# A change to a kernel

A Trainium2 kernel in raw Bass. Each change is traced through the code before it is run; then its result is given, and at the end why.

## The inputs

From the reference program:

~~~python
kernel_name = 'mk_adaln_d1_jaxref_r8_660649'
_drawn_inputs = setup_inputs
def setup_inputs(seed: int=0):
    np.random.seed(seed)
    _w = jnp.asarray
    def _L0_attn_setup():
        import jax, jax.numpy as jnp
        import numpy as np
        B, L, C = (4, 128, 128)
        H = 8
        D = C // H
        MAX_SAMPLES = 32
        HALF_S = MAX_SAMPLES // 2
        S = 2 * HALF_S + 1
        K = 64
        MAX_FREQ = 16.0
        MIN_FREQ = 1.0
        def _silu(v):
            return v * jax.nn.sigmoid(v)
        key = jax.random.key(seed)
        ks = jax.random.split(key, 6)
        x = jax.random.normal(ks[0], (B, L, C), dtype=jnp.float32)
        wave_w = jax.random.normal(ks[1], (2 * H, C), dtype=jnp.float32) * 0.02
        wave_b = jnp.zeros((2 * H,), dtype=jnp.float32)
        kernel_w = jax.random.normal(ks[2], (H * K, C), dtype=jnp.float32) * (0.1 / np.sqrt(C))
        kernel_b = jnp.zeros((H * K,), dtype=jnp.float32)
        out_w = jax.random.normal(ks[3], (C, C), dtype=jnp.float32) * (0.1 / np.sqrt(C))
        return {'x': x, 'wave_w': wave_w, 'wave_b': wave_b, 'kernel_w': kernel_w, 'kernel_b': kernel_b, 'out_w': out_w}
    _L0_attn_in = _L0_attn_setup()
    def _L0_ffn_setup():
        import jax, jax.numpy as jnp
        import numpy as np
        TOP_K = 2
        key = jax.random.key(seed)
        ks = jax.random.split(key, 5)
        B, S, H, E = (2, 128, 128, 8)
        return {'hidden_states': jax.random.normal(ks[0], (B, S, H), dtype=jnp.float32), 'router_w': jax.random.normal(ks[1], (E, H), dtype=jnp.float32) * 0.02, 'router_b': jax.random.normal(ks[2], (E,), dtype=jnp.float32) * 0.02, 'expert_w': jax.random.normal(ks[3], (E, H, H), dtype=jnp.float32) * 0.02, 'expert_b': jax.random.normal(ks[4], (E, H), dtype=jnp.float32) * 0.02}
    _L0_ffn_in = _L0_ffn_setup()
    _L0_c = _w((lambda *s: np.random.randn(*s).astype(np.float32) * 0.05)(16, 128))
    _L0_wmod = _w((lambda *s: np.random.randn(*s).astype(np.float32) * 0.05)(128, 6 * 128) * 128 ** (-0.5))
    _d = {'L0_attn_x': _L0_attn_in['x'], 'L0_attn_wave_w': _L0_attn_in['wave_w'], 'L0_attn_wave_b': _L0_attn_in['wave_b'], 'L0_attn_kernel_w': _L0_attn_in['kernel_w'], 'L0_attn_kernel_b': _L0_attn_in['kernel_b'], 'L0_attn_out_w': _L0_attn_in['out_w'], 'L0_ffn_router_w': _L0_ffn_in['router_w'], 'L0_ffn_router_b': _L0_ffn_in['router_b'], 'L0_ffn_expert_w': _L0_ffn_in['expert_w'], 'L0_ffn_expert_b': _L0_ffn_in['expert_b'], 'L0_c': _L0_c, 'L0_wmod': _L0_wmod}
    _x0 = _d['L0_attn_x']
    _d['L0_attn_x'] = jax.random.normal(jax.random.fold_in(jax.random.key(seed), 1), (16, 256, 128), dtype=_x0.dtype)
    del _x0
    return _d
def setup_inputs(seed=0):
    import zlib
    import numpy as np
    out = dict(_drawn_inputs(seed))
    spreads = {'L0_attn_wave_b': (0.0, 0.8), 'L0_attn_kernel_b': (0.0, 0.8)}
    factors = {'L0_attn_wave_w': 8.0,
     'L0_attn_kernel_w': 8.0,
     'L0_attn_out_w': 8.0,
     'L0_ffn_router_b': 2.758,
     'L0_ffn_expert_b': 8.0}
    for name, (base, spread) in spreads.items():
        noise = np.random.default_rng([zlib.crc32(name.encode()), seed]).standard_normal(out[name].shape)
        drawn = base * np.exp(spread * noise) if base else spread * noise
        out[name] = jnp.asarray(drawn.astype(out[name].dtype))
    for name, factor in factors.items():
        out[name] = (out[name] * factor).astype(out[name].dtype)
    return out
~~~

## The kernel

This version passes the check below. Parts that the changes do not touch are left out, as marked.

~~~python
from contextlib import ExitStack
import numpy as np
import concourse.bass as bass
from concourse import mybir
ALU = mybir.AluOpType
ACT = mybir.ActivationFunctionType
AX = mybir.AxisListType
F32 = mybir.dt.float32
BF16 = mybir.dt.bfloat16
F16 = mybir.dt.float16
P = 128
B, L, C = 16, 256, 128
LT = L // P
H, D = 8, 16
S, HALF = 33, 16
NK = 3
G = -(-L // NK)
LP = NK * G
Q = NK * S
BLK = 6
NB = -(-L // BLK)
NP = 3
PH = NP * H
# ... lines 24 to 33 left out
CHUNKS = [(g, min(g + PER, G)) for g in range(0, G, PER)]
NC = len(CHUNKS)
NW = H * S
def constants():
    q = np.arange(Q)
    k, s = q // S, q % S - HALF
    g = np.arange(G)
    c = {}
# ... lines 42 to 48 stand in the diff
        st[0:H, kk, :] = (k == kk) * s * FREQ_T / H
        st[32:40, kk, :] = (k == kk) * PHASE / H
    c["spread"] = st.reshape(40, NK * Q)
    v = np.zeros((40, 2), np.float32)
# ... lines 53 to 74 left out
def build(nc, t):
    ctx = ExitStack()
    with ctx:
        def sb(name, shape, dt=F32):
            return ctx.enter_context(nc.sbuf_tensor(name, shape, dt))
        def bank(name):
            return ctx.enter_context(nc.psum_tensor(name, [P, 512], F32))
        def sem(name):
# ... lines 83 to 90 stand in the diff
        tscale = sb("tscale", [40, 1])
# ... lines 92 to 97 left out
        kbl = sb("kbl", [NP, NW]); kbr = sb("kbr", [NP, NW]); kbs = sb("kbs", [NP, NP, NW], BF16)
# ... lines 99 to 130 left out
        h = sb("h", [P, LT, C]); hT = sb("hT", [P, LP])
        wv = sb("wv", [40, L])
        ft = sb("ft", [40, LP])
# ... lines 134 to 143 stand in the diff
        clip = sb("clip", [P, LT, NX])
        clipT = [sb(f"clipT{i}", [P, L]) for i in range(2)]
# ... lines 146 to 152 stand in the diff
        aoT = sb("aoT", [P, L])
        y = sb("y", [P, LT, C]); yg = sb("yg", [P, LT, C]); x2 = sb("x2", [P, LT, C])
        st2 = sb("st2", [P, LT, 6]); mv2 = sb("mv2", [P, LT, 2]); rs2 = sb("rs2", [P, LT]); ve2 = sb("ve2", [P, LT])
        xn2 = sb("xn2", [P, LT, C]); xm2 = sb("xm2", [P, LT, C]); h2 = sb("h2", [P, LT, C])
# ... lines 157 to 162 left out
        moe = sb("moe", [P, LT, C])
        ob = [sb(f"ob{i}", [P, LT, C]) for i in range(2)]
        pw = [bank("pw0"), bank("pw1")]
        pp = [bank("pp0"), bank("pp1")]
        pk = bank("pk")
        pz = bank("pz")
        pf = bank("pf")
# ... lines 170 to 181 left out
        s_out = [sem(f"s_out{i}") for i in range(2)]
        v_cast = sem("v_cast")
        v_ln1 = sem("v_ln1")
        s_var1 = sem("s_var1"); s_rstd1 = sem("s_rstd1")
        s_var2 = sem("s_var2"); s_rstd2 = sem("s_rstd2")
        s_xn1 = sem("s_xn1"); p_xm1 = sem("p_xm1")
        s_h = sem("s_h")
        s_hs = sem("s_hs")
# ... lines 190 to 197 left out
        a_c = sem("a_c"); s_c = sem("s_c"); s_cTp = sem("s_cTp"); s_cT = sem("s_cT")
        v_sel = sem("v_sel"); s_sel = sem("s_sel")
        s_zp = sem("s_zp"); s_w = sem("s_w")
        p_split = sem("p_split")
        s_wm = sem("s_wm")
        s_wlp = sem("s_wlp"); s_wl = sem("s_wl")
        v_kap = sem("v_kap"); s_kap = sem("s_kap"); s_prod = sem("s_prod"); s_clip = sem("s_clip")
        s_clTp = sem("s_clTp"); s_clT = sem("s_clT")
        s_pp = sem("s_pp"); s_pick = sem("s_pick")
        s_pw = sem("s_pw"); s_A = sem("s_A"); s_attn = sem("s_attn")
        s_aoT = sem("s_aoT")
# ... lines 209 to 211 left out
        s_mTp = sem("s_mTp"); s_mT = sem("s_mT"); s_mb = sem("s_mb"); s_hm = sem("s_hm")
        s_moe = sem("s_moe"); v_out = sem("v_out"); s_ob = sem("s_ob")
        block = ctx.enter_context(nc.Block())
        class Steps:
            def __init__(self, eng, semaphore, per, b):
                self.eng, self.sem, self.per, self.b, self.k = eng, semaphore, per, b, 0
# ... lines 218 to 221 left out
            def wait(self):
                self.eng.wait_ge(self.sem, self.b * self.per + self.k)
# ... lines 224 to 229 stand in the diff
            return hs[par][:, :, :].rearrange("p (x a) (q d) -> p x (a q) d", a=2, q=2)[:, :, 0:4:3, :]
# ... lines 231 to 245 stand in the diff
        def _(sp):
# ... lines 247 to 253 stand in the diff
                              (kwl[:, :].rearrange("p (h s) -> p h s", h=H), "kwT"), (kbl[:, :], "kbl"), (mrow[:, :], "mrow"),
# ... lines 255 to 258 left out
                if name == "rb":
                    src = src.rearrange("(a e) -> a e", a=1).to_broadcast([P, E])
                if name == "kbl":
                    src = src.to_broadcast([NP, NW])
# ... lines 263 to 272 stand in the diff
            sp.dma_start(kwz[:, :, (NK - 1) * S:NK * S], t["kwT"]).then_inc(s_wts, 16)
            for k in range(NK):
                sp.dma_start(kb[k * S:(k + 1) * S, :], t["kb"]).then_inc(s_wts, 16)
            sp.dma_start(wvT[:, 0:H], t["wvT"][:, 0:H]).then_inc(s_wts, 16)
            sp.dma_start(wvT[:, 32:40], t["wvT"][:, H:2 * H]).then_inc(s_wts, 16)
            sp.dma_start(wvb[0:H, :], t["wvb"][0:H, :]).then_inc(s_wts, 16)
            sp.dma_start(wvb[32:40, :], t["wvb"][H:2 * H, :]).then_inc(s_wts, 16)
# ... lines 280 to 313 stand in the diff
        @block.gpsimd
        def _(pool):
# ... lines 316 to 330 left out
            nc.gpsimd.tensor_copy(esel[:, :], esel32[:, :]).then_inc(s_esel, 1)
# ... lines 332 to 345 stand in the diff
                for i in range(LT):
                    ins = nc.gpsimd.tensor_tensor(
                        h_of(par)[:, i * H // 2:(i + 1) * H // 2],
                        xm1[:, i, :].rearrange("p (j a d) -> p j a d", a=2, d=D),
                        mf[par][:, 0, :].rearrange("p (j a d) -> p j a d", a=2, d=D), ALU.add)
                ins.then_inc(s_hs, 1)
            def front_dist(b):
                pool.wait_ge(a_cb, b + 1)
                if not first(b):
                    pool.wait_ge(s_cTp, b)
                nc.gpsimd.tensor_tensor(cc_[:, :, :], cb_[:, :, :],
                                        mrow[:, :].rearrange("p (a l) -> p a l", a=1).to_broadcast([P, LT, L]),
                                        ALU.subtract).then_inc(p_cc, 1)
            def front_split(b):
                pool.wait_ge(s_w, H * (b + 1))
                if not first(b):
                    pool.wait_ge(s_wm, b)
                st = Steps(pool, p_split, SPLIT, b)
                def part(n, src):
                    st.did(nc.gpsimd.tensor_tensor(
                        wp[:, :, n * H:(n + 1) * H], src[:, :, :],
                        zero[0:Q, :].rearrange("p (a b) -> p a b", b=1).to_broadcast([Q, G, H]), ALU.add))
                part(0, w)
                st.wait()
                st.did(nc.gpsimd.tensor_tensor(wr[:, :, :], w[:, :, :], wp[:, :, 0:H], ALU.subtract))
                st.wait()
                part(1, wr)
                st.wait()
                st.did(nc.gpsimd.tensor_tensor(wp[:, :, 2 * H:3 * H], wr[:, :, :], wp[:, :, H:2 * H], ALU.subtract))
            def front_prod(b):
                pool.wait_ge(s_kap, b + 1)
                pool.wait_ge(s_wl, 2 * b + 2)
                if not first(b):
                    pool.wait_ge(s_clip, b)
                for i in range(LT):
                    wrow = wl[:, i, :].rearrange("p (h s) -> p h s", s=S)
                    nc.gpsimd.tensor_tensor(pl[:, i * H:(i + 1) * H, :], wrow[:, :, 0:LOW],
                                            kl[:, i:i + 1, :].to_broadcast([P, H, LOW]), ALU.mult)
# ... lines 384 to 402 stand in the diff
            def prologue():
# ... lines 404 to 406 left out
                nc.scalar.activation(mod[:, 0:512], pw[0][0:B, :], ACT.Copy).then_inc(s_modc, 1)
# ... lines 408 to 417 stand in the diff
                    act.wait_ge(s_pw, 8 * b)
# ... lines 419 to 425 stand in the diff
                act.wait_ge(s_hTp, b + 1)
                nc.scalar.activation(hT[:, 0:L], pf[:, 0:L], ACT.Copy).then_inc(s_hT, 1)
            def front_wave(b):
                act.wait_ge(s_wvp, b + 1)
# ... lines 430 to 436 stand in the diff
                act.wait_ge(s_zp, 2 * b + half + 1)
                if half == 0 and not first(b):
                    act.wait_ge(p_split, SPLIT * b)
                for j in range(4):
                    hh = 4 * half + j
                    nc.scalar.activation(w[:, :, hh], pz[0:Q, j * G:(j + 1) * G], ACT.Silu,
                                         bias=kb[:, hh:hh + 1]).then_inc(s_w, 1)
            def front_wl(b, i):
# ... lines 445 to 447 left out
                nc.scalar.activation(wl[:, i, :], (pf, pa)[i][:, 0:NW], ACT.Silu).then_inc(s_wl, 1)
# ... lines 449 to 464 left out
                nc.scalar.activation(cc_[:, :, :], cc_[:, :, :], ACT.Relu, bias=1.0, scale=-1.0).then_inc(s_c, 1)
# ... lines 466 to 512 stand in the diff
            def prologue():
                nc.vector.memset(pick[:, :, :], 0.0).then_inc(v_cast, 1)
                nc.vector.memset(one[:, :], 1.0).then_inc(v_cast, 1)
# ... lines 516 to 519 left out
                nc.vector.tensor_scalar(gsign[:, :, :], gates, 0.0, 2.0, ALU.is_ge, ALU.mult).then_inc(s_gate, 1)
                nc.vector.tensor_scalar(scales, scales, 1.0, None, ALU.add).then_inc(s_mod, 1)
                dve.wait_ge(s_gate, 1)
                nc.vector.scalar_tensor_tensor(gabs[:, :, :], gates, -1.0, gates, ALU.mult, ALU.max).then_inc(s_gate, 1)
                dve.wait_ge(s_gate, 2)
                nc.vector.tensor_scalar(gabs[:, :, :], gabs[:, :, :], 0.25, None, ALU.max).then_inc(s_mod, 1)
                dve.wait_ge(s_mod, 2)
# ... lines 527 to 545 stand in the diff
                for i in range(LT):
# ... lines 547 to 556 left out
                for i in range(LT):
# ... lines 558 to 564 stand in the diff
                     xn1).then_inc(s_xn1, 1)
            def front_pos(b, par):
                dve.wait_ge(s_posp, b + 1)
                nc.vector.tensor_tensor(pos[:, :], pf[0:Q, 0:G], posc[:, :], ALU.add).then_inc(s_pos, 1)
# ... lines 569 to 575 left out
                nc.vector.scalar_tensor_tensor(nlf[:, :], lp[:, :], -1.0, invf[:, :], ALU.mult, ALU.mult).then_inc(s_lin, 1)
                nc.vector.tensor_tensor(hclip[par][0:NX, :], pf[0:NX, 384:384 + C], own[:, :], ALU.mult).then_inc(s_hc, 1)
            def front_round(b):
# ... lines 579 to 582 left out
                nc.vector.tensor_scalar(ca_[:, :, :], cb_[:, :, :], ROUND, ROUND, ALU.add, ALU.subtract).then_inc(s_rnd, 1)
            def front_kappa(b):
# ... lines 585 to 587 left out
                for i in range(LT):
                    ins = nc.vector.tensor_scalar(posl[:, i, :], srow[:, :], fp[:, i, 0:1], lp[:, i:i + 1], ALU.mult, ALU.add)
                st.did(ins)
                st.wait()
                st.did(nc.vector.tensor_scalar(kl[:, :, :], posl[:, :, 0:LOW], 0.0, -1.0, ALU.min, ALU.max))
# ... lines 593 to 602 stand in the diff
                st.did(nc.vector.tensor_tensor(
# ... lines 604 to 620 stand in the diff
                    dve.wait_ge(s_clTp, b)
# ... lines 622 to 628 stand in the diff
                        dve.wait_ge(s_attn, b)
                for m in range(LT):
# ... lines 631 to 638 stand in the diff
                row = lambda j: mk[par][:, j:j + 1, :].to_broadcast([P, LT, C])
                st = Steps(dve, v_ln2, LN2_STEPS, b)
                st.did(nc.vector.tensor_tensor(yg[:, :, :], y[:, :, :], row(0), ALU.mult))
                st.wait()
                st.did(nc.vector.tensor_tensor(x2[:, :, :], yg[:, :, :], xk[par][:, :, :], ALU.add))
                st.wait()
                st.did(norm(b, st, s_var2, s_rstd2, ve2, x2, st2, mv2, rs2, xn2))
                st.wait()
# ... lines 647 to 658 stand in the diff
                for i in range(LT):
                    ins = nc.vector.max(top[:, i, :], lg[:, i, :])
                st.did(ins)
                st.wait()
                hold()
                for i in range(LT):
                    ins = nc.vector.max_index(topi[:, i, :], top[:, i, :], lg[:, i, :])
                st.did(ins)
                st.wait()
                st.did(nc.vector.tensor_copy(topf[:, :, :], topi[:, :, :]))
                st.wait()
                for i in range(LT):
                    ins = nc.vector.tensor_scalar(top1[:, i, :], erow[:, :], topf[:, i, 0:1], None, ALU.is_equal)
                st.did(ins)
                st.wait()
                if not first(b):
                    dve.wait_ge(s_mTp, b)
                for i in range(LT):
# ... lines 677 to 683 stand in the diff
                    h2T[:, :].rearrange("p (a l) -> p a l", a=1).to_broadcast([P, 2, L]), ALU.mult).then_inc(s_hm, 1)
            def back_out(b, hb, par):
# ... lines 686 to 722 stand in the diff
            mm = nc.tensor.matmul
            def prologue():
                pe.wait_ge(s_silc, 1)
                mm(pw[0][0:B, :], scT[:, :], wmod[:, 0:512], start=True, stop=True)
                mm(pw[1][0:B, 0:256], scT[:, :], wmod[:, 512:768], start=True, stop=True).then_inc(s_modp, 1)
                pe.wait_ge(s_const, 16 * (N_CONST - 1))
# ... lines 729 to 737 stand in the diff
                    pe.wait_ge(s_wm, b + 1)
# ... lines 739 to 746 stand in the diff
                    pe.wait_ge(s_pick, NC * b + NC)
                for m in range(LT):
                    n = 2 * hp + m
                    if n >= 2 or not first(b):
                        pe.wait_ge(s_A, 8 * b + n - 1)
                    for part in range(NP):
                        x0 = part * H + 2 * hp
# ... lines 754 to 762 stand in the diff
                    for a in range(2):
                        for j in range(H // 2):
                            hh = 2 * j + a
                            mm(pa[32 * j:32 * j + 32, 0:L], hs[par][:, m * H + hh, :], A[:, m, hh, :],
                               start=(m == 0 and a == 0), stop=False)
                for j in range(H // 2):
                    ins = mm(pa[32 * j:32 * j + 32, 0:L], hclip[par][:, 32 * j:32 * j + 32], clipT[par][:, :],
                             start=False, stop=True)
                ins.then_inc(s_attn, 1)
            def front_hT(b):
                pe.wait_ge(s_h, b + 1)
                if not first(b):
                    pe.wait_ge(s_cT, b)
# ... lines 776 to 778 left out
            def front_wave(b):
                pe.wait_ge(s_hT, b + 1)
                mm(pf[0:40, L:2 * L], wvT[:, :], hT[:, 0:L], start=True, stop=True).then_inc(s_wvp, 1)
            def front_pos(b):
# ... lines 783 to 787 left out
                for i in range(LT):
                    ins = mm(pf[0:NX, 384:384 + C], ends[:, i, :], h[:, i, :],
                             start=(i == 0), stop=(i == LT - 1))
                ins.then_inc(s_posp, 1)
# ... lines 792 to 799 stand in the diff
                        ins = mm(pz[0:Q, j * G:(j + 1) * G], kwz[:, 4 * half + j, lo:lo + Q],
                                 hT[:, k * G:(k + 1) * G], start=(k == 0), stop=(k == NK - 1))
                ins.then_inc(s_zp, 1)
            def front_rows(b, i):
# ... lines 804 to 811 stand in the diff
            def front_clT(b):
# ... lines 813 to 817 left out
            def front_cT(b):
                pe.wait_ge(s_c, b + 1)
                pe.wait_ge(s_wl, 2 * b + 1)
                for m in range(LT):
                    for i in range(LT):
# ... lines 823 to 851 stand in the diff
                else:
                    pe.wait_ge(s_hm, 4 * b + n)
                for j in range(2):
                    e = 2 * n + j
                    ins = mm(pk[:, j * L:(j + 1) * L], esel[:, e * P:(e + 1) * P], mkTb[:, :], start=True, stop=True)
                ins.then_inc(s_mb, 1)
# ... lines 858 to 910 stand in the diff
    import concourse.bacc as bacc
    from concourse.bass_utils import run_bass_kernel_spmd
    a = lambda x: np.ascontiguousarray(np.asarray(x))
    K = L0_attn_kernel_w.shape[0] // H
# ... lines 915 to 939 left out
~~~

## The check

Each version is built for the chip and then run in the instruction-level simulator with its race detector on. The run must end, and the outputs must be finite and agree with the reference within bounds. A version can fail by a data race, a semaphore race, a deadlock, NaN or inf, wrong values, a read of memory that it has not written, or a refusal by the build. The simulator fills memory that was never written with NaN and refuses most reads of bytes that still belong to an earlier tile.

## Change 1, to the kernel above

~~~diff
--- before.py
+++ after.py
@@ -42,7 +42,7 @@
     c["ident"] = np.eye(P, dtype=np.float32)
     ctr = np.repeat((BLK * np.arange(NB) + (BLK - 1) / 2 - MIDDLE) / (2 * REACH), G)
     c["ctr"] = np.broadcast_to(ctr, (Q, NB * G)).astype(np.float16)
-    c["kmask"] = np.repeat((k[:, None] == np.arange(NK)[None, :]).astype(np.float32), PH, axis=1)
+    c["kmask"] = (k[:, None] == np.arange(NK)[None, :]).astype(np.float32)
     c["posc"] = (G * k[:, None] + g[None, :] + FREQ_MID * s[:, None]).astype(np.float32)
     st = np.zeros((40, NK, Q), np.float32)
     for kk in range(NK):
@@ -83,8 +83,7 @@
             return ctx.enter_context(nc.semaphore(name))
         ident = sb("ident", [P, P])
         ctr = sb("ctr", [Q, NB * G], F16)
-        kmask32 = sb("kmask32", [Q, NK * PH])
-        kmask = sb("kmask", [Q, NK * PH], BF16)
+        kmask = sb("kmask", [Q, NK])
         posc = sb("posc", [Q, G])
         spread = sb("spread", [40, NK, Q])
         mean = sb("mean", [40, 2])
@@ -134,10 +133,10 @@
         pos = sb("pos", [Q, G])
         pos16 = sb("pos16", [Q, G], F16)
         dist = sb("dist", [Q, NB, G], mybir.dt.int16)
-        sel = [sb(f"sel{i}", [Q, NB, G], BF16) for i in range(2)]
+        sel = sb("sel", [Q, NB, G], BF16)
         w = sb("w", [Q, G, H])
         wr = sb("wr", [Q, G, H]); wp = sb("wp", [Q, G, PH], BF16)
-        wm = [sb(f"wm{i}", [Q, G, NK * PH], BF16) for i in range(2)]
+        wm = sb("wm", [Q, G, NK * PH], BF16)
         wl = sb("wl", [P, LT, NW]); posl = sb("posl", [P, LT, S])
         kl = sb("kl", [P, LT, LOW]); kh = sb("kh", [P, LT, HIGH])
         pl = sb("pl", [P, LT * H, LOW]); ph = sb("ph", [P, LT * H, HIGH])
@@ -146,7 +145,7 @@
         fp = sb("fp", [P, LT, 2]); invf = sb("invf", [P, LT]); lp = sb("lp", [P, LT]); nlf = sb("nlf", [P, LT])
         ca_ = sb("ca_", [P, LT, L]); cb_ = sb("cb_", [P, LT, L])
         cc_ = sb("cc_", [P, LT, L])
-        cTm = [sb(f"cTm{i}", [P, LT, L]) for i in range(2)]
+        cTm = sb("cTm", [P, LT, L])
         hclip = [sb(f"hclip{i}", [P, C]) for i in range(2)]
         pick = sb("pick", [P, PH, LP], BF16)
         A = sb("A", [P, LT, H, L])
@@ -224,6 +223,7 @@
         def hold():
             nc.vector.memset(spare[:, :], 0.0)
         LN1_STEPS, LN2_STEPS, LIN_STEPS, SEL_STEPS, KAP_STEPS, TOP_STEPS, SPLIT = 2, 6, 2, 2, 3, 4, 4
+        MT_AT, MB_AT = 3, (5, 7, 9, 11)
         def first(b, n=1):
             return isinstance(b, int) and b < n
         def h_of(par):
@@ -231,15 +231,15 @@
         def schedule(eng, iteration, prologue=None):
             if prologue:
                 prologue()
-            iteration(-1, 0, True, False, False)
-            iteration(0, 0, True, True, False)
-            iteration(1, 0, True, True, True)
-            iteration(2, 1, True, True, True)
-            with eng.Fori(1, (B - 2) // 2) as r:
-                iteration(2 * r + 1, r, True, True, True, 1)
-                iteration(2 * r + 2, r + 1, True, True, True, 0)
-            iteration(B - 1, (B - 2) // 2, False, True, True)
-            iteration(B, B // 2, False, False, True)
+            def peeled(i):
+                iteration(i, i // 2, i % 2, i + 2 < B, 0 <= i + 1 < B, 0 <= i < B, i >= 1)
+            for i in range(-2, 3):
+                peeled(i)
+            with eng.Fori(1, (B - 4) // 2) as r:
+                iteration(2 * r + 1, r, 1, True, True, True, True)
+                iteration(2 * r + 2, r + 1, 0, True, True, True, True)
+            for i in range(B - 3, B + 1):
+                peeled(i)
         N_CONST = 24
         N_WTS = 1 + NK + 2 + 2
         @block.sync
@@ -247,7 +247,7 @@
             for dst, name in ((cT[:, :], "cT"), (wmod[:, :], "wmod")):
                 sp.dma_start(dst, t[name]).then_inc(s_wmod, 16)
             n = 0
-            for dst, name in ((ident[:, :], "ident"), (ctr[:, :], "ctr"), (kmask32[:, :], "kmask"), (posc[:, :], "posc"),
+            for dst, name in ((ident[:, :], "ident"), (ctr[:, :], "ctr"), (kmask[:, :], "kmask"), (posc[:, :], "posc"),
                               (spread[:, :, :].rearrange("p a b -> p (a b)"), "spread"), (mean[:, :], "mean"),
                               (tscale[:, :], "tscale"), (expand32[:, :], "expand"), (srow[:, :], "srow"),
                               (ends[:, :, :].rearrange("p a b -> p (a b)"), "ends"), (own[:, :], "own"),
@@ -263,10 +263,10 @@
                 sp.dma_start(dst, src).then_inc(s_const, 16)
                 n += 1
             assert n == N_CONST - 1
-            def load_front(b, hb, par):
+            def load_front(b, par):
                 sp.dma_start(xf[par][:, :, :], t["x"][bass.ds(b, 1)].rearrange("a (t p) c -> p (a t) c", p=P)).then_inc(s_xf[par], 16)
                 sp.dma_start(mf[par][:, :, :], t["mod"][bass.ds(b, 1), 0:2].to_broadcast([P, 2, C])).then_inc(s_mf[par], 16)
-            def load_back(b, hb, par):
+            def load_back(b, par):
                 sp.dma_start(xk[par][:, :, :], t["x"][bass.ds(b, 1)].rearrange("a (t p) c -> p (a t) c", p=P)).then_inc(s_xk[par], 16)
                 sp.dma_start(mk[par][:, :, :], t["mod"][bass.ds(b, 1), 2:6].to_broadcast([P, 4, C])).then_inc(s_mk[par], 16)
             sp.wait_ge(s_zero, 4)
@@ -280,34 +280,27 @@
             sp.wait_ge(s_mod, 3)
             sp.dma_start(t["mod"].rearrange("b s c -> b (s c)"), mod[:, :]).then_inc(s_modd, 16)
             sp.wait_ge(s_modd, 16)
-            def iteration(i, hb, front, mid, back, par=None):
-                if par is None:
-                    par = i % 2
-                if back:
-                    sp.wait_ge(s_ob, i)
-                else:
-                    sp.wait_ge(s_hs, i + 2)
-                if back:
-                    sp.dma_start(t["out"][bass.ds(i - 1, 1)].rearrange("a (t p) c -> p (a t) c", p=P),
-                                 ob[1 - par][:, :, :]).then_inc(s_out[1 - par], 16)
-            load_front(0, 0, 0)
-            load_front(1, 0, 1)
-            load_back(0, 0, 0)
-            iteration(-1, 0, True, False, False)
-            load_front(2, 1, 0)
-            load_back(1, 0, 1)
-            iteration(0, 0, True, True, False)
-            load_front(3, 1, 1)
+            def store(b, par):
+                sp.wait_ge(s_ob, b + 1)
+                sp.dma_start(t["out"][bass.ds(b, 1)].rearrange("a (t p) c -> p (a t) c", p=P),
+                             ob[par][:, :, :]).then_inc(s_out[par], 16)
+            load_front(0, 0)
+            load_front(1, 1)
+            load_back(0, 0)
+            load_back(1, 1)
+            sp.wait_ge(s_hs, 1)
+            load_front(2, 0)
             with sp.Fori(0, (B - 4) // 2) as r:
                 for i, par in ((2 * r + 1, 1), (2 * r + 2, 0)):
-                    iteration(i, 0, True, True, True, par)
-                    load_back(i + 1, 0, 1 - par)
-                    load_front(i + 3, 0, 1 - par)
-            for i in (B - 3, B - 2):
-                iteration(i, 0, True, True, True)
-                load_back(i + 1, 0, 1 - i % 2)
-            iteration(B - 1, 0, False, True, True)
-            iteration(B, 0, False, False, True)
+                    store(i - 1, 1 - par)
+                    load_front(i + 2, par)
+                    load_back(i + 1, 1 - par)
+            for i in range(B - 3, B + 1):
+                store(i - 1, (i - 1) % 2)
+                if i + 2 < B:
+                    load_front(i + 2, i % 2)
+                if i + 1 < B:
+                    load_back(i + 1, (i + 1) % 2)
             for p_ in range(2):
                 sp.wait_ge(s_out[p_], 16 * B // 2)
         N_ZERO = 13
@@ -332,14 +325,14 @@
             def rstd(b, ready, ve, out, done):
                 pool.wait_ge(ready, b + 1)
                 nc.gpsimd.tensor_tensor(out[:, :], ve[:, :], mhalf[:, :], ALU.pow).then_inc(done, 1)
-            def front_h(b, par):
+            def pre_h(b, par):
                 pool.wait_ge(s_xn1, b + 1)
                 nc.gpsimd.tensor_tensor(xm1[:, :, :], xn1[:, :, :], mf[par][:, 1:2, :].to_broadcast([P, LT, C]),
                                         ALU.mult).then_inc(p_xm1, 1)
                 pool.wait_ge(p_xm1, b + 1)
                 nc.gpsimd.tensor_tensor(h[:, :, :], xm1[:, :, :], mf[par][:, 0:1, :].to_broadcast([P, LT, C]),
                                         ALU.add).then_inc(s_h, 1)
-            def front_hs(b, par):
+            def pre_hs(b, par):
                 pool.wait_ge(s_h, b + 1)
                 if not first(b, 2):
                     pool.wait_ge(s_attn, b - 1)
@@ -384,19 +377,17 @@
                     ins = nc.gpsimd.tensor_tensor(ph[:, i * H:(i + 1) * H, :], wrow[:, :, S - HIGH:S],
                                                   kh[:, i:i + 1, :].to_broadcast([P, H, HIGH]), ALU.mult)
                 ins.then_inc(s_prod, 1)
-            def iteration(i, hb, front, mid, back, par=None):
-                if par is None:
-                    par = i % 2
-                if front:
-                    rstd(i + 1, s_var1, ve1, rs1, s_rstd1)
-                    front_h(i + 1, 1 - par)
-                if back:
-                    rstd(i - 1, s_var2, ve2, rs2, s_rstd2)
-                if front:
-                    front_hs(i + 1, 1 - par)
-                    front_split(i + 1)
-                    front_dist(i + 1)
-                    front_prod(i + 1)
+            def iteration(i, hb, par, pre, front, mid, back):
+                F = lambda f, *a: f(*a) if front else None
+                F(front_split, i + 1)
+                if mid:
+                    rstd(i, s_var2, ve2, rs2, s_rstd2)
+                F(front_dist, i + 1)
+                F(front_prod, i + 1)
+                if pre:
+                    rstd(i + 2, s_var1, ve1, rs1, s_rstd1)
+                    pre_h(i + 2, par)
+                    pre_hs(i + 2, par)
             schedule(pool, iteration)
         @block.scalar
         def _(act):
@@ -408,10 +399,10 @@
                 nc.scalar.activation(mod[:, 512:768], pw[1][0:B, 0:256], ACT.Copy).then_inc(s_modc, 1)
                 act.wait_ge(s_const, 16 * (N_CONST - 1))
                 act.wait_ge(s_wts, 16 * N_WTS)
-            def back_aoT(b):
+            def mid_aoT(b):
                 act.wait_ge(s_attn, b + 1)
                 nc.scalar.activation(aoT[:, :], pa[:, 0:L], ACT.Copy).then_inc(s_aoT, 1)
-            def mid_pick(b, n):
+            def front_pick(b, n):
                 g0, g1 = CHUNKS[n]
                 act.wait_ge(s_pp, NC * b + n + 1)
                 if n == 0 and not first(b):
@@ -419,7 +410,7 @@
                 src = pp[n % 2][0:NB, 0:(g1 - g0) * NK * PH].rearrange("p (g k x) -> p g k x", k=NK, x=PH)
                 dst = pick[0:NB, :, :].rearrange("p x (k g) -> p g k x", g=G)[:, g0:g1]
                 nc.scalar.activation(dst, src, ACT.Copy).then_inc(s_pick, 1)
-            def back_y(b):
+            def mid_y(b):
                 act.wait_ge(s_yp, b + 1)
                 nc.scalar.activation(y[:, :, :].rearrange("p t c -> p (t c)"), pk[:, L:2 * L], ACT.Silu).then_inc(s_y, 1)
             def front_hT(b):
@@ -430,7 +421,7 @@
                 nc.scalar.activation(wv[:, :], pf[0:40, L:2 * L], ACT.Silu, bias=wvb[:, 0:1]).then_inc(a_wv, 1)
                 act.wait_ge(a_wv, b + 1)
                 nc.scalar.activation(ft[:, 0:L], wv[:, :], ACT.Tanh, scale=tscale[:, 0:1]).then_inc(s_ft, 1)
-            def back_h2T(b):
+            def mid_h2T(b):
                 act.wait_ge(s_h2Tp, b + 1)
                 nc.scalar.activation(h2T[:, :], pk[:, 0:L], ACT.Copy).then_inc(s_h2T, 1)
             def front_w(b, half):
@@ -466,47 +457,36 @@
             def front_clT(b, par):
                 act.wait_ge(s_clTp, b + 1)
                 nc.scalar.activation(clipT[par][0:NX, :], pa[0:NX, 0:L], ACT.Copy).then_inc(s_clT, 1)
-            def front_cT(b, par):
+            def front_cT(b):
                 act.wait_ge(s_cTp, b + 1)
-                nc.scalar.activation(cTm[par][:, :, :].rearrange("p t l -> p (t l)"), pf[:, :], ACT.Copy).then_inc(s_cT, 1)
-            def back_mT(b):
+                if not first(b):
+                    act.wait_ge(s_A, 8 * b)
+                nc.scalar.activation(cTm[:, :, :].rearrange("p t l -> p (t l)"), pf[:, :], ACT.Copy).then_inc(s_cT, 1)
+            def mid_mT(b):
                 act.wait_ge(s_mTp, b + 1)
                 nc.scalar.activation(mkT[:, :], pk[0:E, 0:L], ACT.Copy).then_inc(s_mT, 1)
                 nc.scalar.activation(mkTb[:, :], pk[0:E, 0:L], ACT.Copy).then_inc(s_mT, 1)
-            def iteration(i, hb, front, mid, back, par=None):
-                if par is None:
-                    par = i % 2
+            def iteration(i, hb, par, pre, front, mid, back):
                 F = lambda f, *a: f(*a) if front else None
                 M = lambda f, *a: f(*a) if mid else None
-                K = lambda f, *a: f(*a) if back else None
-                K(back_aoT, i - 1)
-                M(mid_pick, i, 0)
-                M(mid_pick, i, 1)
-                K(back_y, i - 1)
-                M(mid_pick, i, 2)
-                M(mid_pick, i, 3)
                 F(front_hT, i + 1)
-                M(mid_pick, i, 4)
                 F(front_wave, i + 1)
-                M(mid_pick, i, 5)
-                M(mid_pick, i, 6)
                 F(front_w, i + 1, 0)
-                M(mid_pick, i, 7)
-                M(mid_pick, i, 8)
-                M(mid_pick, i, 9)
                 F(front_w, i + 1, 1)
                 F(front_number, i + 1)
-                M(mid_pick, i, 10)
-                K(back_h2T, i - 1)
-                M(mid_pick, i, 11)
-                M(mid_pick, i, 12)
                 F(front_wl, i + 1, 0)
+                M(mid_aoT, i)
+                M(mid_y, i)
                 F(front_wl, i + 1, 1)
                 F(front_near, i + 1)
+                M(mid_h2T, i)
                 F(front_c, i + 1)
-                K(back_mT, i - 1)
                 F(front_clT, i + 1, 1 - par)
-                F(front_cT, i + 1, 1 - par)
+                F(front_cT, i + 1)
+                for n in range(NC):
+                    F(front_pick, i + 1, n)
+                    if n == MT_AT:
+                        M(mid_mT, i)
             schedule(act, iteration, prologue)
         @block.vector
         def _(dve):
@@ -527,19 +507,18 @@
                 nc.vector.scalar_tensor_tensor(gates, gsign[:, :, :], -1.0, gabs[:, :, :], ALU.add, ALU.mult).then_inc(s_mod, 1)
                 dve.wait_ge(s_const, 16 * (N_CONST - 1))
                 nc.vector.tensor_copy(expand[:, :], expand32[:, :]).then_inc(v_cast, 1)
-                nc.vector.tensor_copy(kmask[:, :], kmask32[:, :]).then_inc(v_cast, 1)
                 nc.vector.tensor_copy(kbs[:, 0, :], kbl[:, :]).then_inc(v_cast, 1)
-                dve.wait_ge(v_cast, 5)
+                dve.wait_ge(v_cast, 4)
                 nc.vector.tensor_tensor(kbr[:, :], kbl[:, :], kbs[:, 0, :], ALU.subtract).then_inc(v_cast, 1)
-                dve.wait_ge(v_cast, 6)
+                dve.wait_ge(v_cast, 4)
                 nc.vector.tensor_copy(kbs[:, 1, :], kbr[:, :]).then_inc(v_cast, 1)
-                dve.wait_ge(v_cast, 7)
+                dve.wait_ge(v_cast, 4)
                 nc.vector.tensor_tensor(kbs[:, 2, :], kbr[:, :], kbs[:, 1, :], ALU.subtract).then_inc(v_cast, 1)
                 nc.vector.tensor_scalar(kbt[:, 0, :], kbs[:, 0, :], ident[0:NP, 0:1], None, ALU.mult).then_inc(v_cast, 1)
-                dve.wait_ge(v_cast, 9)
+                dve.wait_ge(v_cast, 8)
                 nc.vector.scalar_tensor_tensor(kbt[:, 1, :], kbs[:, 1, :], ident[0:NP, 1:2], kbt[:, 0, :],
                                                ALU.mult, ALU.add).then_inc(v_cast, 1)
-                dve.wait_ge(v_cast, 10)
+                dve.wait_ge(v_cast, 8)
                 nc.vector.scalar_tensor_tensor(kbp[:, :], kbs[:, 2, :], ident[0:NP, 2:3], kbt[:, 1, :],
                                                ALU.mult, ALU.add).then_inc(v_cast, 1)
             def norm(b, st, var_ready, rstd_ready, ve, x_, stats, mv, rstd, xn):
@@ -558,7 +537,7 @@
                     ins = nc.vector.tensor_scalar(xn[:, i, :], x_[:, i, :], mv[:, i, 0:1], rstd[:, i:i + 1],
                                                   ALU.subtract, ALU.mult)
                 return ins
-            def front_norm(b, hb, par):
+            def pre_norm(b, hb, par):
                 dve.wait_ge(s_xf[par], 16 * (hb + 1))
                 dve.wait_ge(s_mf[par], 16 * (hb + 1))
                 norm(b, Steps(dve, v_ln1, LN1_STEPS, b), s_var1, s_rstd1, ve1, xf[par], st1, mv1, rs1,
@@ -593,10 +572,10 @@
                 st.did(nc.vector.tensor_scalar(kh[:, :, :], posl[:, :, S - HIGH:S], -float(L - 1), 0.0, ALU.add, ALU.max))
                 st.wait()
                 nc.vector.tensor_scalar(kh[:, :, :], kh[:, :, :], 1.0, None, ALU.min).then_inc(s_kap, 1)
-            def front_sel(b, par):
+            def front_sel(b):
                 dve.wait_ge(s_pos, b + 1)
-                if not first(b, 2):
-                    dve.wait_ge(s_pp, NC * (b - 1))
+                if not first(b):
+                    dve.wait_ge(s_pp, NC * b)
                 st = Steps(dve, v_sel, SEL_STEPS, b)
                 st.did(nc.vector.tensor_scalar(pos16[:, :], pos[:, :], MIDDLE, 0.5 / REACH, ALU.subtract, ALU.mult))
                 st.wait()
@@ -604,17 +583,14 @@
                     dist[:, :, :], pos16[:, :].rearrange("p (a g) -> p a g", a=1).to_broadcast([Q, NB, G]),
                     ctr[:, :].rearrange("p (j g) -> p j g", g=G), ALU.subtract))
                 st.wait()
-                nc.vector.tensor_scalar(sel[par][:, :, :], dist[:, :, :], 0.0, None, ALU.is_equal).then_inc(s_sel, 1)
-            def front_wm(b, par):
+                nc.vector.tensor_scalar(sel[:, :, :], dist[:, :, :], 0.0, None, ALU.is_equal).then_inc(s_sel, 1)
+            def front_wm(b):
                 dve.wait_ge(s_hs, b + 1)
                 dve.wait_ge(p_split, SPLIT * (b + 1))
-                if not first(b, 2):
-                    dve.wait_ge(s_pp, NC * (b - 1))
-                nc.vector.tensor_tensor(
-                    wm[par][:, :, :].rearrange("p g (k x) -> p g k x", k=NK),
-                    wp[:, :, :].rearrange("p g (a x) -> p g a x", a=1).to_broadcast([Q, G, NK, PH]),
-                    kmask[:, :].rearrange("p (a k x) -> p a k x", a=1, k=NK).to_broadcast([Q, G, NK, PH]),
-                    ALU.mult).then_inc(s_wm, 1)
+                for k in range(NK):
+                    ins = nc.vector.tensor_scalar(wm[:, :, k * PH:(k + 1) * PH], wp[:, :, :], kmask[:, k:k + 1], None,
+                                                  ALU.mult)
+                ins.then_inc(s_wm, 1)
             def front_clip(b):
                 dve.wait_ge(s_prod, b + 1)
                 if not first(b):
@@ -622,7 +598,7 @@
                 nc.vector.tensor_reduce(clip[:, :, 0:H], pl[:, :, :].rearrange("p (t h) s -> p t h s", t=LT), AX.X, ALU.add)
                 nc.vector.tensor_reduce(clip[:, :, H:NX], ph[:, :, :].rearrange("p (t h) s -> p t h s", t=LT), AX.X,
                                         ALU.add).then_inc(s_clip, 1)
-            def mid_A(b, hp, par):
+            def mid_A(b, hp):
                 if hp == 0:
                     dve.wait_ge(s_cT, b + 1)
                     if not first(b):
@@ -631,8 +607,8 @@
                     dve.wait_ge(s_pw, 8 * b + 2 * hp + m + 1)
                     nc.vector.tensor_tensor(
                         A[:, m, 2 * hp:2 * hp + 2, :], pw[m][:, :].rearrange("p (h l) -> p h l", h=2),
-                        cTm[par][:, m:m + 1, :].to_broadcast([P, 2, L]), ALU.mult).then_inc(s_A, 1)
-            def back_norm(b, hb, par):
+                        cTm[:, m:m + 1, :].to_broadcast([P, 2, L]), ALU.mult).then_inc(s_A, 1)
+            def mid_norm(b, hb, par):
                 dve.wait_ge(s_xk[par], 16 * (hb + 1))
                 dve.wait_ge(s_mk[par], 16 * (hb + 1))
                 dve.wait_ge(s_y, b + 1)
@@ -647,12 +623,12 @@
                 st.did(nc.vector.tensor_tensor(xm2[:, :, :], xn2[:, :, :], row(2), ALU.mult))
                 st.wait()
                 nc.vector.tensor_tensor(h2[:, :, :], xm2[:, :, :], row(1), ALU.add).then_inc(s_h2, 1)
-            def back_logits(b):
+            def mid_logits(b):
                 dve.wait_ge(s_lgp, b + 1)
                 nc.vector.tensor_tensor(
                     lg[:, :, :], pk[:, L:L + LT * E].rearrange("p (t e) -> p t e", e=E),
                     rb[:, :].rearrange("p (a e) -> p a e", a=1).to_broadcast([P, LT, E]), ALU.add).then_inc(s_lg, 1)
-            def back_top(b):
+            def mid_top(b):
                 dve.wait_ge(s_lg, b + 1)
                 hold()
                 st = Steps(dve, v_top, TOP_STEPS, b)
@@ -677,7 +653,7 @@
                     ins = nc.vector.scalar_tensor_tensor(mask[:, i, :], erow[:, :], topf[:, i, 1:2], top1[:, i, :],
                                                          ALU.is_equal, ALU.add)
                 ins.then_inc(s_mask, 1)
-            def back_hm(b, n):
+            def mid_hm(b, n):
                 dve.wait_ge(s_mb, 4 * b + n + 1)
                 nc.vector.tensor_tensor(
                     hm[:, 2 * n:2 * n + 2, :], pk[:, :].rearrange("p (e l) -> p e l", e=2),
@@ -686,37 +662,34 @@
                 dve.wait_ge(s_moe, b + 1)
                 if not first(b, 2):
                     dve.wait_ge(s_out[par], 16 * hb)
-                nc.vector.tensor_tensor(moe[:, :, :], pz[:, 0:L].rearrange("p (t c) -> p t c", c=C),
+                nc.vector.tensor_tensor(moe[:, :, :], pk[:, 0:L].rearrange("p (t c) -> p t c", c=C),
                                         mk[par][:, 3:4, :].to_broadcast([P, LT, C]), ALU.mult).then_inc(v_out, 1)
                 dve.wait_ge(v_out, b + 1)
                 nc.vector.tensor_tensor(ob[par][:, :, :], moe[:, :, :], x2[:, :, :], ALU.add).then_inc(s_ob, 1)
-            def iteration(i, hb, front, mid, back, par=None):
-                if par is None:
-                    par = i % 2
-                fh = (i + 1) // 2 if isinstance(i, int) else (hb if par == 0 else hb + 1)
-                bh = (i - 1) // 2 if isinstance(i, int) else (hb - 1 if par == 0 else hb)
+            def iteration(i, hb, par, pre, front, mid, back):
+                bh = hb - 1 + par
                 F = lambda f, *a: f(*a) if front else None
                 M = lambda f, *a: f(*a) if mid else None
                 K = lambda f, *a: f(*a) if back else None
-                F(front_norm, i + 1, fh, 1 - par)
-                K(back_norm, i - 1, bh, 1 - par)
+                M(mid_A, i, 0)
+                M(mid_A, i, 1)
                 F(front_pos, i + 1, 1 - par)
+                M(mid_A, i, 2)
+                K(back_out, i - 1, bh, 1 - par)
                 F(front_round, i + 1)
+                M(mid_A, i, 3)
+                F(front_sel, i + 1)
                 F(front_kappa, i + 1)
-                F(front_sel, i + 1, 1 - par)
-                K(back_logits, i - 1)
-                K(back_top, i - 1)
-                M(mid_A, i, 0, par)
-                M(mid_A, i, 1, par)
-                F(front_wm, i + 1, 1 - par)
+                M(mid_norm, i, hb, par)
+                F(front_wm, i + 1)
+                M(mid_logits, i)
+                M(mid_top, i)
                 F(front_clip, i + 1)
-                M(mid_A, i, 2, par)
-                K(back_hm, i - 1, 0)
-                M(mid_A, i, 3, par)
-                K(back_hm, i - 1, 1)
-                K(back_hm, i - 1, 2)
-                K(back_hm, i - 1, 3)
-                K(back_out, i - 1, bh, 1 - par)
+                M(mid_hm, i, 0)
+                if pre:
+                    pre_norm(i + 2, hb + 1, par)
+                for n in range(1, 4):
+                    M(mid_hm, i, n)
             schedule(dve, iteration, prologue)
         @block.tensor
         def _(pe):
@@ -729,9 +702,9 @@
                 pe.wait_ge(s_wts, 16 * N_WTS)
                 pe.wait_ge(s_zero, N_ZERO)
                 pe.wait_ge(s_esel, 1)
-                pe.wait_ge(v_cast, 11)
+                pe.wait_ge(v_cast, 8)
                 pe.wait_ge(s_modc, 2)
-            def mid_select(b, n, par):
+            def front_select(b, n):
                 g0, g1 = CHUNKS[n]
                 if n == 0:
                     pe.wait_ge(s_sel, b + 1)
@@ -739,8 +712,8 @@
                 if n >= 2 or not first(b):
                     pe.wait_ge(s_pick, NC * b + max(n - 1, 0))
                 for g in range(g0, g1):
-                    ins = mm(pp[n % 2][0:NB, (g - g0) * NK * PH:(g - g0 + 1) * NK * PH], sel[par][:, :, g],
-                             wm[par][:, g, :], start=True, stop=True)
+                    ins = mm(pp[n % 2][0:NB, (g - g0) * NK * PH:(g - g0 + 1) * NK * PH], sel[:, :, g],
+                             wm[:, g, :], start=True, stop=True)
                 ins.then_inc(s_pp, 1)
             def mid_expand(b, hp):
                 if hp == 0:
@@ -754,9 +727,9 @@
                         ins = mm(pw[m][:, :], expand[:, m * P:(m + 1) * P], pick[:, x0:x0 + 2, 0:L],
                                  start=(part == 0), stop=(part == NP - 1))
                     ins.then_inc(s_pw, 1)
-            def mid_attend(b, par, front):
+            def mid_attend(b, par):
                 pe.wait_ge(s_A, 8 * b + 8)
-                pe.wait_ge(s_clT, b + 2 if front else b + 1)
+                pe.wait_ge(s_clT, b + 1)
                 pe.wait_ge(s_hc, b + 1)
                 pe.wait_ge(s_hs, b + 1)
                 for m in range(LT):
@@ -792,8 +765,8 @@
             def front_project(b, half):
                 if half == 1:
                     pe.wait_ge(s_w, H * b + 4)
-                elif not first(b, 3):
-                    pe.wait_ge(v_out, b - 2)
+                elif not first(b):
+                    pe.wait_ge(s_w, H * b)
                 for j in range(4):
                     for k in range(NK):
                         lo = (NK - 1 - k) * S
@@ -804,8 +777,8 @@
                 if i == 0:
                     pe.wait_ge(s_hc, b + 1)
                     pe.wait_ge(s_fpr, b + 1)
-                elif not first(b, 2):
-                    pe.wait_ge(s_aoT, b - 1)
+                elif not first(b):
+                    pe.wait_ge(s_aoT, b)
                 dst = (pf, pa)[i][:, 0:NW]
                 mm(dst, hT[:, i * P:(i + 1) * P], kwl[:, :], start=True, stop=False)
                 mm(dst, one[:, :], kbp[:, :], start=False, stop=True).then_inc(s_wlp, 1)
@@ -823,29 +796,29 @@
                         ins = nc.tensor.transpose(pf[:, m * L + i * P:m * L + (i + 1) * P],
                                                   cc_[:, i, m * P:(m + 1) * P], ident[:, :])
                 ins.then_inc(s_cTp, 1)
-            def back_y(b):
+            def mid_y(b):
                 pe.wait_ge(s_aoT, b + 1)
                 if not first(b):
-                    pe.wait_ge(s_hm, 4 * b)
+                    pe.wait_ge(v_out, b)
                 for i in range(LT):
                     ins = mm(pk[:, L + i * C:L + (i + 1) * C], aoT[:, i * P:(i + 1) * P], owT[:, :], start=True, stop=True)
                 ins.then_inc(s_yp, 1)
-            def back_h2T(b):
+            def mid_h2T(b):
                 pe.wait_ge(s_h2, b + 1)
                 for i in range(LT):
                     ins = nc.tensor.transpose(pk[:, i * P:(i + 1) * P], h2[:, i, :], ident[:, :])
                 ins.then_inc(s_h2Tp, 1)
-            def back_router(b):
+            def mid_router(b):
                 pe.wait_ge(s_h2T, b + 1)
                 for i in range(LT):
                     ins = mm(pk[:, L + i * E:L + (i + 1) * E], h2T[:, i * P:(i + 1) * P], rwT[:, :], start=True, stop=True)
                 ins.then_inc(s_lgp, 1)
-            def back_mT(b):
+            def mid_mT(b):
                 pe.wait_ge(s_mask, b + 1)
                 for i in range(LT):
                     ins = nc.tensor.transpose(pk[0:E, i * P:(i + 1) * P], mask[:, i, :], ident[:, :])
                 ins.then_inc(s_mTp, 1)
-            def back_mb(b, n):
+            def mid_mb(b, n):
                 if n == 0:
                     pe.wait_ge(s_mT, 2 * b + 2)
                     pe.wait_ge(s_lg, b + 1)
@@ -858,53 +831,39 @@
             def back_experts(b):
                 pe.wait_ge(s_hm, 4 * b + 4)
                 for i in range(LT):
-                    dst = pz[:, i * C:(i + 1) * C]
+                    dst = pk[:, i * C:(i + 1) * C]
                     for e in range(E):
                         mm(dst, hm[:, e, i * P:(i + 1) * P], weT[:, e, :], start=(e == 0), stop=False)
                     ins = mm(dst, mkT[:, i * P:(i + 1) * P], eb[:, :], start=False, stop=True)
                 ins.then_inc(s_moe, 1)
-            def iteration(i, hb, front, mid, back, par=None):
-                if par is None:
-                    par = i % 2
+            def iteration(i, hb, par, pre, front, mid, back):
                 F = lambda f, *a: f(*a) if front else None
                 M = lambda f, *a: f(*a) if mid else None
                 K = lambda f, *a: f(*a) if back else None
-                M(mid_select, i, 0, par)
-                M(mid_select, i, 1, par)
-                K(back_y, i - 1)
-                M(mid_select, i, 2, par)
-                M(mid_select, i, 3, par)
                 F(front_hT, i + 1)
-                M(mid_select, i, 4, par)
-                M(mid_select, i, 5, par)
+                M(mid_expand, i, 0)
                 F(front_wave, i + 1)
-                M(mid_select, i, 6, par)
                 F(front_project, i + 1, 0)
-                M(mid_select, i, 7, par)
-                M(mid_select, i, 8, par)
+                M(mid_expand, i, 1)
+                F(front_project, i + 1, 1)
                 F(front_pos, i + 1)
-                M(mid_select, i, 9, par)
-                F(front_project, i + 1, 1)
-                M(mid_select, i, 10, par)
-                K(back_h2T, i - 1)
-                M(mid_select, i, 11, par)
-                M(mid_select, i, 12, par)
+                M(mid_expand, i, 2)
+                K(back_experts, i - 1)
+                M(mid_expand, i, 3)
                 F(front_rows, i + 1, 0)
+                M(mid_attend, i, par)
+                M(mid_y, i)
                 F(front_rows, i + 1, 1)
-                K(back_router, i - 1)
-                M(mid_expand, i, 0)
-                K(back_mT, i - 1)
-                M(mid_expand, i, 1)
-                M(mid_expand, i, 2)
+                M(mid_h2T, i)
                 F(front_clT, i + 1)
-                K(back_mb, i - 1, 0)
                 F(front_cT, i + 1)
-                M(mid_expand, i, 3)
-                K(back_mb, i - 1, 1)
-                K(back_mb, i - 1, 2)
-                K(back_mb, i - 1, 3)
-                K(back_experts, i - 1)
-                M(mid_attend, i, par, front)
+                M(mid_router, i)
+                for n in range(NC):
+                    F(front_select, i + 1, n)
+                    if n == MT_AT:
+                        M(mid_mT, i)
+                    if n in MB_AT:
+                        M(mid_mb, i, MB_AT.index(n))
             schedule(pe, iteration, prologue)
 def kernel(L0_attn_x, L0_attn_wave_w, L0_attn_wave_b, L0_attn_kernel_w, L0_attn_kernel_b, L0_attn_out_w,
            L0_ffn_router_w, L0_ffn_router_b, L0_ffn_expert_w, L0_ffn_expert_b, L0_c, L0_wmod):
~~~

### Trace

1. Hunks in order.
- `kmask` constant: [Q, NK*PH] becomes [Q, NK], F32; `kmask32` is gone.
- `sel`, `wm` and `cTm` become single buffers.
- `MT_AT` and `MB_AT` are added.
- `schedule` peels -2..2, loops, then peels B-3..B, with a new `pre` stage.
- Sync: `store`, new load order.
- Pool: `front_h` and `front_hs` become `pre_h` and `pre_hs`; iteration reordered.
- Scalar: picks move to front, back work to mid; `front_cT` waits on `s_A`.
- Vector prologue: the `kmask` copy is removed and the `v_cast` thresholds become 4, 4, 4, 8, 8.
- Vector: `front_sel` waits `NC * b`; `front_wm` is three tensor_scalars; iteration reordered.
- Tensor: `v_cast` wait 11 becomes 8; `front_select` moves to front; experts write `pk`; iteration reordered.

2. Does the schedule cover every batch once? B=16. `peeled` runs -2,-1,0,1,2. `Fori(1, 6)` gives r=1..5 and i=3..12, and the last peel gives 13..16. Sync uses `Fori(0, 6)`, so i=1..12, then 13..16. At i=-2, hb=-1 and par=0, so `pre_norm(0, 0, 0)`. At i=-1, `pre_norm(1, 0, 1)`. At loop r=3, i=7: `pre_norm(9, 4, 1)`, and 9//2=4. At i=8, hb=4: `pre_norm(10, 5, 0)`. `bh = hb - 1 + par` gives 0 at i=1 and 0 at i=2. The indices agree.

3. Are loads safe against earlier readers? `load_front(2, 0)` follows `sp.wait_ge(s_hs, 1)`, which is the last user of `mf[0]` for batch 0 and stands behind `s_xn1`, raised by the last reader of `xf[0]`. At i=1, `store(0)` waits for `s_ob` 1. DVE raised that after `front_wm(1)`, which waited for `s_hs` 2, so `load_front(3, 1)` is ordered. `load_back(2, 0)` comes after batch 0's `back_out`, the last reader of `mk[0]`. Closed.

4. Single buffers.
- `sel` for b is written after `dve.wait_ge(s_pp, NC * b)`, when every select of b-1 is finished.
- `wm` is written later on the same queue, behind that wait.
- `cTm` is rewritten after `act.wait_ge(s_A, 8 * b)`, when all products of b-1 are complete.
- `pick` is rewritten after `act.wait_ge(s_pw, 8 * b)`.

5. Is the new `wm` instruction legal? It reads BF16 `wp` with the F32 pointer scalar `kmask[:, k:k + 1]`. The Trainium skill's DVE scalar-operand page allows a [P,1] scalar at its own dtype. Both start at partition 0. `kmask` arrives under `s_const`, for which the DVE prologue waits. Legal.

6. Vector prologue, `v_cast` by hand. In the old code the values were pick 1, one 2, expand 3, kmask 4, kbs0 5, and the wait for 5 followed, so the left-out lines add none. In the new code the values are:
- pick 1, one 2, expand 3, kbs0 4; `dve.wait_ge(v_cast, 4)` covers kbs0.
- `kbr` is written by the subtract, raising 5.
- `dve.wait_ge(v_cast, 4)` is already met.
- `tensor_copy(kbs[:, 1, :], kbr[:, :])` reads `kbr`, raising 6.
- `dve.wait_ge(v_cast, 4)` is met again; the next subtract reads `kbr` and `kbs[:, 1, :]`, raising 7.
- `kbt[:, 0, :]` raises 8; the wait for 8 covers it.
- `kbt[:, 1, :]` raises 9.
- `dve.wait_ge(v_cast, 8)` is met before 9; `kbp` reads `kbt[:, 1, :]`, raising 10.

7. Could the queue itself order these? The Trainium skill's VectorE page says that the DRAIN does not make a same-engine read-after-write safe and that AWS's compiler treats one as needing a semaphore. Between the `kbr` write and the `kbs[:, 1, :]` read there is only a wait that was satisfied before the `kbr` write. Nothing orders the write with the read. The same holds for `kbs[:, 1, :]` into the next subtract, and for `kbt[:, 1, :]` into `kbp`. This is a data race on every schedule, in the prologue.

8. The tensor side: `pe.wait_ge(v_cast, 8)` is met with `kbp` (10) outstanding. `front_rows` reads `kbp[:, :]` later, behind `s_hc`, which DVE raises on a later instruction. So the gap there is covered only through the DVE's FIFO order. It is weaker than step 7.

9. Do the reordered queues still advance? At i=0, front and mid are both true.
- DVE: `mid_norm(0)`, `front_wm(1)`, `mid_logits(0)`, `mid_top(0)`, `front_clip(1)`.
- PE: `mid_h2T(0)`, `front_clT(1)`, `front_cT(1)`, `mid_router(0)`.

`mid_logits(0)` waits for `s_lgp` 1, raised by `mid_router(0)`, which stands behind `front_clT(1)`. The body of `front_clT` is left out. It raises `s_clTp` for the transposed `clip`, and `clip` is produced under `s_clip` by `front_clip(1)`, behind `mid_logits(0)` on DVE. If the unseen body waits for `s_clip` at b+1, as its data needs, the two queues block each other at i=0. In the old order the router preceded `front_clT`, so no cycle existed. The deciding wait is unprinted, and this stop would come long after the prologue.

10. Remaining places.
- `pk`: `mid_y(b)` waits for `v_out` b, after the experts' result is read. `back_experts(i-1)` waits for `s_hm` 4b+4, so earlier readers of the bank are finished.
- `pa`: `front_rows(i+1, 1)` waits for `s_aoT` i+1, and ACT's `mid_aoT(i)` stands before `front_wl(i+1, 1)`.
- `pz`: half 0 waits for `s_w` H*b, so all Silu reads are complete.
- `pp`: each chunk waits for the pick two before it.

These close.

11. Weighing. Two faults stand. The prologue's stale thresholds leave `kbr` to `kbs[:, 1, :]`, `kbs[:, 1, :]` to the next subtract, and `kbt[:, 1, :]` to `kbp` unordered on DVE, and these are met before any iteration begins. The PE/DVE cycle over `s_clip` and `s_lgp` at i=0 is likely but later, and rests partly on an unprinted wait. The expected first failure is the data race on `kbr`, with a hang as the alternative.

Verdict before the run: it fails with a data race (chance of passing: 3 in 100).

### Result

The version failed with a data race.

~~~text
RaceCondition: Single-core race (core 0)
READ(kbr) without proper synchronization with prior op WRITE(kbr) which is DVE instruction #10, but this READ is only synchronized with DVE instructions through #9.
Prior Instruction I-1186 : DVE TensorTensor wait:S[v_cast]>=4 out=[dt.float32@kbr_set:[[264, 3], [1, 264]]] in=[dt.float32@kbl_set:[[264, 3], [1, 264]], dt.bfloat16@kbs_set:[[792, 3], [1, 264]]] op=AluOpType.subtract  update:S[v_cast]++1
Current Instruction I-1188 : DVE TensorCopy wait:S[v_cast]>=4 out=[dt.bfloat16@kbs_set+264:[[792, 3], [1, 264]]] in=[dt.float32@kbr_set:[[264, 3], [1, 264]]]  update:S[v_cast]++1
~~~

## Trying a fix

Step 6 found this fault: the write is the `kbr` subtract, DVE instruction #10, which raises `v_cast` to 5; the read is the copy to `kbs[:, 1, :]`, whose wait for 4 covers instructions only through #9. The same slip leaves 4, 8 and the tensor side's 8 where 6, 9 and 10 belong.

~~~diff
--- before.py
+++ after.py
@@ -511,7 +511,7 @@
                 dve.wait_ge(v_cast, 4)
                 nc.vector.tensor_tensor(kbr[:, :], kbl[:, :], kbs[:, 0, :], ALU.subtract).then_inc(v_cast, 1)
-                dve.wait_ge(v_cast, 4)
+                dve.wait_ge(v_cast, 5)
                 nc.vector.tensor_copy(kbs[:, 1, :], kbr[:, :]).then_inc(v_cast, 1)
-                dve.wait_ge(v_cast, 4)
+                dve.wait_ge(v_cast, 6)
                 nc.vector.tensor_tensor(kbs[:, 2, :], kbr[:, :], kbs[:, 1, :], ALU.subtract).then_inc(v_cast, 1)
                 nc.vector.tensor_scalar(kbt[:, 0, :], kbs[:, 0, :], ident[0:NP, 0:1], None, ALU.mult).then_inc(v_cast, 1)
@@ -519,5 +519,5 @@
                 nc.vector.scalar_tensor_tensor(kbt[:, 1, :], kbs[:, 1, :], ident[0:NP, 1:2], kbt[:, 0, :],
                                                ALU.mult, ALU.add).then_inc(v_cast, 1)
-                dve.wait_ge(v_cast, 8)
+                dve.wait_ge(v_cast, 9)
                 nc.vector.scalar_tensor_tensor(kbp[:, :], kbs[:, 2, :], ident[0:NP, 2:3], kbt[:, 1, :],
                                                ALU.mult, ALU.add).then_inc(v_cast, 1)
@@ -703,5 +703,5 @@
                 pe.wait_ge(s_zero, N_ZERO)
                 pe.wait_ge(s_esel, 1)
-                pe.wait_ge(v_cast, 8)
+                pe.wait_ge(v_cast, 10)
                 pe.wait_ge(s_modc, 2)
             def front_select(b, n):
~~~

The waits 4, 5, 6, 8, 9 and the final 10 each equal the count raised by the producer, and ten increments exist, so the prologue closes and cannot stall there. The order of step 9 remains: `front_clT(1)` likely waits for `front_clip(1)`, which stands behind `mid_logits(0)`, while `mid_router(0)` stands behind `front_clT(1)`. A deadlock at i=0 is therefore the expected next result. Chance of passing: 6 in 100.

The patched version deadlocked.

~~~text
DeadlockException: Deadlock detected!
simulate(): machine quiescent with 21 timeline(s) still parked — deadlock:
  core 0 I-1329: parked on SemWait { wait: SyncWait { sync_type: semaphore, id: 177, ant_name: Some("s_lgp"), wait_mode: sem_ge_imm, wait_value: Some(1), wait_reg: None }, receive_overhead_ns: 7 }
  core 0 I-1331: parked on DeviceAcquire { device: Engine { engine: DVE, component: WAIT_STAGE }, role: OTHER, parts: DeviceParts { mask: 65535, mode: 0 } }
  core 0 I-1332: parked on DeviceAcquire { device: Engine { engine: DVE, component: WAIT_STAGE }, role: OTHER, parts: DeviceParts { mask: 65535, mode: 0 } }
  core 0 I-1333: parked on DeviceAcquire { device: Engine { engine: DVE, component: WAIT_STAGE }, role: OTHER, parts: DeviceParts { mask: 65535, mode: 0 } }
[cut]
~~~

### A second try, on top of the first

The race on `kbr` is gone, and the deadlock it hid now shows. The message, which is cut, has I-1329 parked on `s_lgp` at 1; the DVE entries after it wait for its wait stage. That wait is `mid_logits(0)` at i=0. Its increment comes from `mid_router(0)`, which the change put behind `front_clT(1)` and `front_cT(1)` on the tensor queue. `front_clT(1)` likely waits for `s_clip` at 2, raised by `front_clip(1)`, which stands behind `mid_logits(0)` and `mid_top(0)` on DVE. Step 9 drew this cycle. A repair must issue the router before `front_clT`, as the old order did, or the clip before the logits. Moving the router up suffices: it needs only `s_h2T`, whose scalar-queue copy already stands before `front_c` and `front_clT`.

~~~diff
--- before.py
+++ after.py
@@ -856,7 +856,7 @@
                 F(front_rows, i + 1, 1)
                 M(mid_h2T, i)
+                M(mid_router, i)
                 F(front_clT, i + 1)
                 F(front_cT, i + 1)
-                M(mid_router, i)
                 for n in range(NC):
                     F(front_select, i + 1, n)
~~~

With the router ahead, `s_lgp` reaches 1 without `front_clip(1)`; DVE passes `mid_logits(0)` and `mid_top(0)`, sums the clip and frees `front_clT(1)`. The scalar side already runs `mid_h2T` before `front_c`, so no reverse wait appears among printed lines. No count or space changes, and the router's `pk` columns have the same earlier readers. The remaining risk is a left-out wait, or a race in the steady loop that neither run reached. Chance of passing: 82 in 100.

The patched version passed the check.

The pass bears out the recounted `v_cast` waits together with the router's new place. The recounted waits were run alone and ended in the deadlock; the router's move was not run without them. The patched version was not run on a chip. Both faults are cured. The second cause guessed that the left-out body of `front_clT` waits for `s_clip`, and the pass fits that guess. What is given up is a part of the new order: `front_clT` and `front_cT` no longer go ahead of the router on PE.

## Why change 1 failed

The rule for the race is in the Trainium skill's VectorE page: the DRAIN does not make a same-engine read-after-write safe. It measured a stale tail on trn2 when a `tensor_copy` read the tail of what the previous op wrote; the copy here reads all of `kbr`, and what a chip would do with it was not run. Before the change, the waits 5, 6, 7, 9 and 10 covered the five producers.

The deadlock's rule is that each engine takes its waits in queue order. Two queues stop for good when each one's front wait needs an increment that stands behind the other's. The first kernel put the router ahead of `front_clT` on PE.

The trace in hindsight. The forecast named the first failure rightly. Steps 6 and 7 decided it: the recount of `v_cast` gives 5 for `kbr` against a wait of 4. Step 10 is false in "each chunk waits for the pick two before it". For n = 0 with b at least 1 the wait is `NC * b`, the pick immediately before it; with 13 chunks, chunk 12 used the same `pp[0]`, so that is the one needed. The place still closes.

Step 9 foresaw the deadlock that the first try uncovered. Step 11 offered the hang as an alternative to the race; it was a second fault behind it. Step 8's doubt about `kbp` was not reported; in the patched version the wait of 10 removes it.

To carry over. When a change removes an increment from a semaphore that counts a chain of dependent writes, recount the value each producer reaches and compare it with every later wait on that semaphore, on the same engine and on others. When it also reorders queues, look for queues, two or more, whose waits need one another's later increments.
